# A change to a kernel

A Trainium2 kernel in raw Bass. Each change is traced through the code before it is run; then its result is given, and at the end why.

## The inputs

From the reference program:

~~~python
kernel_name = 'mk_lm_tower_d1_tok_ids256_r4_a0401b'
~~~

The reference program's inputs, by name, type and shape:

~~~text
x: int32 [1, 2048]
L0_tok_emb: float32 [64, 128]
L0_tok_pos: float32 [8, 128]
L0_tok_lw1: float32 [128, 256]
L0_tok_lb1: float32 [256]
L0_tok_lw2: float32 [256, 128]
L0_tok_lb2: float32 [128]
L0_tok_lln_g: float32 [128]
L0_tok_lln_b: float32 [128]
L0_tok_pool_w: float32 [128, 128]
L0_tok_pool_b: float32 [128]
L0_tok_msg_w1: float32 [256, 128]
L0_tok_msg_b1: float32 [128]
L0_tok_msg_w2: float32 [128, 128]
L0_tok_msg_b2: float32 [128]
L0_tok_upd_w1: float32 [256, 128]
L0_tok_upd_b1: float32 [128]
L0_tok_upd_w2: float32 [128, 128]
L0_tok_upd_b2: float32 [128]
L0_tok_mln_g: float32 [128]
L0_tok_mln_b: float32 [128]
L0_tok_bc_w: float32 [128, 128]
L0_tok_bc_b: float32 [128]
L0_tok_fln_g: float32 [128]
L0_tok_fln_b: float32 [128]
L0_tok_head_w: float32 [128, 64]
L0_attn_qkv_w: float32 [64, 192]
L0_attn_qkv_b: float32 [192]
L0_attn_proj_w: float32 [64, 64]
L0_attn_proj_b: float32 [64]
L0_attn_rpb_table: float32 [127, 8]
L0_ffn_W_fx: float32 [64, 512]
L0_ffn_b_fx: float32 [512]
L0_ffn_W_x: float32 [64, 512]
L0_ffn_b_x: float32 [512]
L0_ffn_W_slice: float32 [64, 64]
L0_ffn_b_slice: float32 [64]
L0_ffn_W_q: float32 [64, 64]
L0_ffn_W_k: float32 [64, 64]
L0_ffn_W_v: float32 [64, 64]
L0_ffn_W_out: float32 [512, 64]
L0_ffn_b_out: float32 [64]
L0_ffn_temperature: float32 [1, 8, 1, 1]
~~~

## The kernel

This version passes the check below. Parts that the changes do not touch are left out, as marked.

~~~python
from contextlib import ExitStack
import concourse.bass as bass
from concourse import mybir
ALU = mybir.AluOpType
ACT = mybir.ActivationFunctionType
F32 = mybir.dt.float32
BF16 = mybir.dt.bfloat16
I32 = mybir.dt.int32
AX = mybir.AxisListType
P = 128
T = 2048
V = 64
C = 8
D = 128
# ... lines 15 to 18 left out
H = 8
DH = V // H
BINS = 127
G = 64
DF = 64
TILES = T // P
SPAN = 512
SPANS = T // SPAN
# ... lines 27 to 32 left out
SHIFT_ROW = 64
PROBS = 6
VW = DH + 1
Q_PARTS = [0, 0, 0, 1, 1, 2]
K_PARTS = [0, 1, 2, 0, 1, 0]
ATT_STEPS = SPANS * 2 * TILES
# ... lines 39 to 55 left out
    for lo, hi, kind in segments(span, J):
# ... lines 57 to 70 left out
def tower(nc, ids_dram, line_in, packs, out):
    with ExitStack() as ctx:
        def sb(name, shape, dt=F32):
            return ctx.enter_context(nc.sbuf_tensor(name, shape, dt))
        pk = {}
        W = {}
        for name, pieces in PACKS.items():
            rows = DF if name == "small" else P
            pk[name] = sb("pack_" + name, [rows, sum(n for _, n in pieces)])
            at = 0
# ... lines 81 to 85 left out
        prob = sb("prob", [P, PROBS, 2, SPAN])
        hosts = {"wT": [wT[:, :, :].rearrange("p a t -> p (a t)"), 0],
                 "prob": [prob[:, :, :, :].rearrange("p a b t -> p (a b t)"), 0]}
        def carve(host, n):
            flat, at = hosts[host]
# ... lines 91 to 100 left out
        nat = wT[:, :, :].rearrange("p a t -> p (a t)")[:, 0:TILES * (P + V)].rearrange("p (t n) -> p t n", t=TILES)
# ... lines 102 to 115 left out
        st = sb("st", [P, TILES, 6])
        mv = sb("mv", [P, TILES, 2])
# ... lines 118 to 124 left out
        h1 = sb("h1", [P, TILES, V])
        xa = sb("xa", [P, TILES, P])
# ... lines 127 to 131 left out
        parts = sb("parts", [P, 2, 3, SPAN], BF16)
        squares = sb("squares", [P, P])
        bound = sb("bound", [P, 3 * H + 1])
        shift = sb("shift", [P, 8])
        shift_b = sb("shift_b", [P, 2], BF16)
        vals = sb("vals", [P, 3, TILES, H, VW])
        early_vals = vals[:, :, :, :, :].rearrange("p a t h d -> p (a t h d)")
        fxT = early_vals[0:DF, 0:H * P]
        gF = early_vals[0:DF, H * P:2 * H * P]
# ... lines 141 to 147 stand in the diff
        wc = sb("wc", [P, H * G])
        vo_fold = sb("vo_fold", [P, H * V])
        qk_fold = [pk["early"][:, 0:4 * P], pk["mlp"][:, 0:4 * P]]
        m8 = sb("m8", [P, 4, H])
# ... lines 152 to 158 left out
        sa = Pf[:, 2560:2816]
        saT = Pf[0:DF, 2816:3328]
        mo = Pf[:, 3328:3584].rearrange("p (a o) -> p a o", a=4)
        yT = Pf[:, 3584:4608].rearrange("p (b t) -> p b t", b=2)
# ... lines 163 to 176 stand in the diff
        y_mm y_ok y_T y_done out_done""".split()
        S = {n: ctx.enter_context(nc.semaphore(n)) for n in names}
        def chain(eng, name):
            n = [0]
            def link(ins):
                n[0] += 1
                ins.then_inc(S[name], 1)
                eng.wait_ge(S[name], n[0])
            return link
        def bank(b):
            return ps[:, b, :]
        steps = step_order()
        first = {}
        last = {}
# ... lines 191 to 201 stand in the diff
        def _(sp):
            sp.dma_start(pk["early"][:, :], packs["early"]).then_inc(S["early_in"], 16)
            for half in range(2):
                sp.dma_start(ids[half * V:(half + 1) * V, :], ids_dram[half].partition_broadcast(V)
                             ).then_inc(S["ids_in"], 16)
            sp.dma_start(pk["mlp"][:, :], packs["mlp"]).then_inc(S["mlp_in"], 16)
            sp.dma_start(pk["msg"][:, :], packs["msg"]).then_inc(S["msg_in"], 16)
            sp.dma_start(line[:, :], line_in).then_inc(S["line_in"], 16)
            sp.dma_start(pk["attn"][:, :], packs["attn"]).then_inc(S["attn_in"], 16)
            sp.dma_start(pk["ffn"][:, :], packs["ffn"]).then_inc(S["ffn_in"], 16)
            sp.dma_start(pk["small"][:, :], packs["small"]).then_inc(S["ffn_in"], 16)
            sp.dma_start(fxT, packs["fx"]).then_inc(S["fx_in"], 16)
            sp.wait_ge(S["line_exp"], 1)
            sp.dma_start(line_dram, line[:, :].unsqueeze(1).to_broadcast([H, P, STRIP])).then_inc(S["line_out"], 16)
            sp.wait_ge(S["line_out"], 16)
# ... lines 217 to 238 stand in the diff
                    load_queries(c)
            for c in range(2, SPANS):
                sp.wait_ge(S["scores"], (c - 1) * 2 * TILES * 2)
                load_queries(c)
            for pr in range(2):
                ts = slice(8 * pr, 8 * pr + 8)
                sp.wait_ge(S["y_done"], pr + 1)
                sp.dma_start(out.rearrange("b (t p) v -> p (b t) v", p=P)[:, ts, :], final[:, ts, :]
                             ).then_inc(S["out_done"], 16)
# ... lines 248 to 261 stand in the diff
                nc.gpsimd.tensor_copy(vals[:, 1 + kind, :, :, DH:VW],
                                      ends[:, kind, :].unsqueeze(1).unsqueeze(3).to_broadcast([P, TILES, H, 1])
                                      ).then_inc(S["vals_ok"], 1)
            for c in range(SPANS):
                pool.wait_ge(S["v_ok"], c + 1)
                for kind in range(2):
                    nc.gpsimd.tensor_tensor(vals[:, 1 + kind, 4 * c:4 * c + 4, :, 0:DH],
                                            vals[:, 0, 4 * c:4 * c + 4, :, 0:DH],
                                            ends[:, kind, :].unsqueeze(1).unsqueeze(3).to_broadcast([P, 4, H, DH]),
                                            ALU.mult).then_inc(S["vals_ok"], 1)
# ... lines 272 to 279 left out
        def _(pe):
            mm = nc.tensor.matmul
# ... lines 282 to 288 left out
            for k in range(2):
                mm(bank(1 + k), W["lw1"][:, k * D:(k + 1) * D], zt, start=True, stop=True).then_inc(S["hid_mm"], 1)
            pe.wait_ge(S["fold_in"], 1)
            mm(bank(6)[:, 0:D], W["msg_w2T"], W["upd_w1"][:, D:2 * D], start=True, stop=False, skip_group_check=True)
            mm(bank(6)[:, D:D + 1], W["upd_w1"][:, D:2 * D], W["msg_b2"], start=False, stop=False,
               skip_group_check=True)
            mm(bank(6)[:, 256:256 + V], W["center"], gained_head[:, :], start=False, stop=False,
               skip_group_check=True)
            mm(bank(6)[:, 384:384 + V], fln_b_wide[:, :], W["head_w"], start=False, stop=True,
               skip_group_check=True).then_inc(S["fold_mm"], 1)
# ... lines 299 to 310 left out
            mm(bank(5)[:, 0:N], W["pool_w"], mean_c[:, :], start=True, stop=True).then_inc(S["pool_mm"], 1)
            for r in range(ROUNDS):
                pe.wait_ge(S["hm_ok"], r + 1)
                mm(bank(1)[:, 0:N], W["msg_w1"][:, D:2 * D], hm[:, :], start=True, stop=True).then_inc(S["nbr_mm"], 1)
                mm(bank(0)[:, 0:N], W["msg_w1"][:, 0:D], hm[:, :], start=True, stop=True).then_inc(S["self_mm"], 1)
                mm(bank(2)[:, 0:N], W["upd_w1"][:, 0:D], hm[:, :], start=True, stop=False, skip_group_check=True)
                for b in range(2):
                    mm(bank(3)[:, b * D:(b + 1) * D], hm[:, b * P:(b + 1) * P], ident, start=(b == 0),
                       stop=False, skip_group_check=True)
# ... lines 320 to 325 stand in the diff
                    if r == 0 and j == 0:
                        pe.wait_ge(S["fold_ok"], 1)
                    t = mm(bank(2)[:, lo:N], msg_upd[:, :], gel[:, j, lo:N], start=False, stop=(j == DIST - 1),
                           skip_group_check=True)
                t.then_inc(S["upd_mm"], 1)
                pe.wait_ge(S["upd_ok"], r + 1)
                for b in range(2):
                    t = mm(bank(3)[:, b * D:(b + 1) * D], upd_g[:, b * P:(b + 1) * P], W["upd_w2"], start=False,
# ... lines 334 to 341 stand in the diff
                               start=(c % 2 == 0), stop=(c % 2 == 1), skip_group_check=True)
# ... lines 343 to 363 stand in the diff
                t.then_inc(S["zn_T"], 1)
            pe.wait_ge(S["hm_ok"], ROUNDS + 1)
            mm(bank(0)[:, 0:N], W["bc_w"], hm[:, :], start=True, stop=True).then_inc(S["bc_mm"], 1)
            pe.wait_ge(S["ends_in"], 1)
            mm(bank(4)[:, 0:2 * H], W["ones"][0:H, :], end_diag[:, :], start=True, stop=True).then_inc(S["ends_mm"], 1)
            cT = combT.rearrange("p n c -> p (n c)")
            for k in range(TILES):
                if k % 4 == 0:
                    pe.wait_ge(S["comb_ok"], k // 4 + 1)
                if k >= 4:
# ... lines 374 to 398 stand in the diff
                pe.wait_ge(S["xa_ok"], c + 1)
                if c >= 1:
                    pe.wait_ge(S["v_ok"], c)
                for s in range(4):
                    t = tr(bank(4)[:, s * P:(s + 1) * P], xa[:, 4 * c + s, :], ident)
                t.then_inc(S["x_T"], 1)
            def qkv(c):
                pe.wait_ge(S["xT_ok"], c + 1)
                if c >= 1:
                    pe.wait_ge(S["qk_ok"], 2 * c)
                mm(bank(5), W["qk_w"], xT[:, c * SPAN:(c + 1) * SPAN], start=True, stop=True).then_inc(S["qk_mm"], 1)
                for s in range(4):
                    t = mm(bank(4)[:, s * V:(s + 1) * V], xT[:, (4 * c + s) * P:(4 * c + s + 1) * P], W["v_w"],
                           start=(s == 0), stop=(s == 3), skip_group_check=True)
                t.then_inc(S["v_mm"], 1)
            rows_turned(0)
            qkv(0)
            pe.wait_ge(S["shift_ok"], 2)
            band_total = [0]
# ... lines 418 to 436 stand in the diff
                c, g, J = steps[n]
                grp = 2 * c + g
                if c == 0:
# ... lines 440 to 449 stand in the diff
                    pe.wait_ge(S["band_done"], band_total[0])
                for lo, hi, kind in segments(c, J):
                    for j in range(HG):
                        h = HG * g + j
                        s = (2 * n + j // 2) % PROBS
                        t = mm(ps[32 * j:32 * j + VW, 6 + g, lo:hi], vals[:, kind, J, h, :],
                               prob[:, s, j % 2, lo:hi], start=(n == first[grp] and lo == 0),
                               stop=(n == last[grp]),
                               skip_group_check=True)
                t.then_inc(S["pv_done"], 1)
            def turn(grp):
                pe.wait_ge(S["osb_ok"], grp + 1)
                for s in range(4):
                    t = tr(bank(6 + grp % 2)[:, s * P:(s + 1) * P], osb[:, grp % 2, s * P:(s + 1) * P], ident)
# ... lines 464 to 469 stand in the diff
            def projection(c, b):
                pe.wait_ge(S["aT_ok"], c + 1)
                for s in range(4):
                    t = mm(bank(b)[:, s * V:(s + 1) * V], xT[:, (4 * c + s) * P:(4 * c + s + 1) * P], W["proj_w"],
                           start=(s == 0), stop=(s == 3), skip_group_check=True)
                t.then_inc(S["proj_mm"], 1)
            def x2_turned(c, b):
# ... lines 477 to 480 left out
            def slice_logits(k, b, last_read):
                pe.wait_ge(S["x2T_ok"], k // 4 + 1)
                if last_read:
                    pe.wait_ge(S["slog_read"], last_read)
# ... lines 485 to 503 stand in the diff
            for c in range(1, SPANS):
                at(QKV_AT[c], rows_turned, c)
# ... lines 506 to 531 stand in the diff
            att_turned(c, 0)
            projection(c, 1)
            x2_turned(c, 2)
            for s in range(4):
                slice_logits(4 * c + s, 3 + s, 0)
# ... lines 537 to 544 stand in the diff
            t.then_inc(S["z_T2"], 1)
            pe.wait_ge(S["zT_ok"], 1)
            for h in range(H):
                t = mm(bank(5)[:, h * G:(h + 1) * G], qk_fold[h // 4][:, h % 4 * P:(h % 4 + 1) * P],
                       zT[:, h * G:(h + 1) * G], start=(h == 0), stop=(h == H - 1), skip_group_check=True)
# ... lines 550 to 561 left out
            pe.wait_ge(S["wT_ok"], TILES)
# ... lines 563 to 580 left out
            for pr in range(2):
                pe.wait_ge(S["y_ok"], pr + 1)
# ... lines 583 to 586 left out
        def _(dve):
            v = nc.vector
            link = chain(dve, "dve_step")
            def rsqrt(var, n):
                y, t, ve, vh = (rs[:, i, 0:n] for i in range(4))
                link(v.tensor_scalar(ve, var, EPS, None, ALU.add))
                v.tensor_scalar(vh, ve, -0.5, None, ALU.mult)
                link(v.tensor_scalar(rsi[:, 0:n], ve.bitcast(I32), 1, None, ALU.logical_shift_right))
                link(v.tensor_scalar(y.bitcast(I32), rsi[:, 0:n], -1.0, RSQRT_SEED, ALU.mult, ALU.add))
                for _ in range(3):
                    if n <= 2:
                        for i in range(n):
                            ins = v.tensor_scalar(t[:, i:i + 1], y[:, i:i + 1], y[:, i:i + 1], vh[:, i:i + 1],
                                                  ALU.mult, ALU.mult)
                        link(ins)
                    else:
                        link(v.tensor_tensor(t, y, y, ALU.mult))
                        link(v.tensor_tensor(t, t, vh, ALU.mult))
                    link(v.scalar_tensor_tensor(out=y, in0=t, scalar=1.5, in1=y, op0=ALU.add, op1=ALU.mult))
                return y
            def moments(tiles):
                for i, tile in enumerate(tiles):
                    ins = v.bn_stats(st[:, i, :], tile)
                link(ins)
                for i in range(len(tiles)):
                    ins = v.bn_aggr(mv[:, i, :], st[:, i, :])
                link(ins)
            dve.wait_ge(S["early_in"], 16)
            for a in range(PAIRS):
                ins = v.tensor_tensor(pos2[:, a, :], pos2[:, a, :], W["emb2"], ALU.add)
# ... lines 617 to 619 left out
            for a in range(PAIRS):
                ins = v.tensor_scalar(h0[:, a, :], pos2[:, a, :], mv[:, a, 0:1], y[:, a:a + 1], ALU.subtract, ALU.mult)
            ins.then_inc(S["z_ok"], 1)
            link(v.memset(onehot, 0.0))
            dve.wait_ge(S["z_T"], 1)
            v.tensor_scalar(zt, bank(0), W["lln_g"], W["lln_b"], ALU.mult, ALU.add).then_inc(S["zT_in"], 1)
            dve.wait_ge(S["ids_in"], 32)
            idv = ids.rearrange("p (a n) -> p a n", a=PAIRS)
            for half in range(2):
                q = slice(half * V, (half + 1) * V)
                ins = v.tensor_scalar(onehot[q, half:C:2, :], idv[q, :, :], W["vocab_id"][q, :], None, ALU.is_equal)
            ins.then_inc(S["sel_ok"], 1)
# ... lines 632 to 635 left out
            v.tensor_scalar(fln_b_wide[:, :], W["ones"], W["fln_b"], None, ALU.mult)
            v.tensor_scalar(gained_head[:, :], W["head_w"], W["fln_g"], None, ALU.mult).then_inc(S["fold_in"], 1)
# ... lines 638 to 646 left out
            v.tensor_copy(head_bias[:, :], bank(6)[:, 384:384 + V]).then_inc(S["fold_ok"], 1)
            dve.wait_ge(S["mean_mm"], 1)
            v.tensor_scalar(mean_c[:, :], bank(4)[:, 0:N], 1.0 / C, None, ALU.mult).then_inc(S["mean_ok"], 1)
            dve.wait_ge(S["pool_mm"], 1)
            v.tensor_scalar(hm[:, :], bank(5)[:, 0:N], W["pool_b"], None, ALU.add).then_inc(S["hm_ok"], 1)
            def softmax_shift():
                dve.wait_ge(S["sq_mm"], 1)
# ... lines 654 to 657 left out
                link(v.tensor_scalar(shift[:, 0:1], bound[:, 3 * H:3 * H + 1], -0.5 * (V + 1) * DH ** -0.5, None,
                                     ALU.mult))
                link(v.tensor_copy(shift_b[:, 0:1], shift[:, 0:1]))
                v.tensor_tensor(shift[:, 3:4], shift_b[:, 0:1], W["part_pick"][:, 0:1], ALU.mult)
                link(v.tensor_tensor(shift[:, 1:2], shift[:, 0:1], shift_b[:, 0:1], ALU.subtract))
                link(v.tensor_copy(shift_b[:, 1:2], shift[:, 1:2]))
# ... lines 664 to 676 stand in the diff
                link(v.tensor_copy(nbr[:, DIST - 1:DIST - 1 + N], bank(1)[:, 0:N]))
                dve.wait_ge(S["self_ok"], r + 1)
                if r >= 1:
                    dve.wait_ge(S["gel_raw"], DIST * r)
                for j in range(DIST):
                    v.tensor_tensor(pre[:, j, :], selfm[:, :], nbr[:, j:j + N], ALU.add).then_inc(S["pre_ok"], 1)
# ... lines 683 to 686 left out
                if r == 0:
                    dve.wait_ge(S["ffn_in"], 32)
# ... lines 689 to 691 left out
                if r == 1:
                    link(v.tensor_reduce(line_max[:, :], line[:, :], AX.X, ALU.max, negate=True))
                    v.tensor_scalar(line[:, :], line[:, :], line_max[:, 0:1], None, ALU.add).then_inc(S["line_ok"], 1)
# ... lines 695 to 699 left out
                for b in range(2):
                    ins = v.tensor_scalar(zn[:, b, :], bank(3)[:, b * D:(b + 1) * D], mv[:, b, 0:1], y[:, b:b + 1],
                                          ALU.subtract, ALU.mult)
                ins.then_inc(S["zn_ok"], 1)
# ... lines 704 to 712 left out
            dve.wait_ge(S["pick_ok"], 4)
            for c in range(SPANS):
                n0 = c * SPAN // C
                sl = combT[:, n0:n0 + SPAN // C, :]
                v.tensor_tensor(sl, sl, bcT[:, n0:n0 + SPAN // C].unsqueeze(2).to_broadcast([P, SPAN // C, C]),
                                ALU.add).then_inc(S["comb_ok"], 1)
# ... lines 719 to 739 stand in the diff
                y = rsqrt(mv[:, 0:m, 1], m)
                for i, k in enumerate(ks):
                    ins = v.tensor_scalar(xa[:, k, 0:V], h1[:, k, :], mv[:, i, 0:1], y[:, i:i + 1], ALU.subtract,
                                          ALU.mult)
                    if k % 4 == 3:
                        ins.then_inc(S["xa_ok"], 1)
            def bf16_parts(c):
                a, r_, pt = qk[:, c % 2, :], rest[:, c % 2, :], parts[:, c % 2, :, :]
                dve.wait_ge(S["qk_ok"], 2 * c + 2)
# ... lines 749 to 755 stand in the diff
            def read_out(grp):
                dve.wait_ge(S["pv_done"], last[grp] + 1)
                if grp >= 2:
                    dve.wait_ge(S["att_T"], grp - 1)
                v.tensor_copy(osb[:, grp % 2, :], bank(6 + grp % 2)).then_inc(S["osb_ok"], 1)
            def normalise(grp):
                c, g = grp // 2, grp % 2
                dve.wait_ge(S["att_T"], grp + 1)
# ... lines 764 to 766 left out
                v.tensor_tensor(a.rearrange("p s (j d) -> p s j d", j=HG), o[:, :, :, 0:DH],
                                rec[:, :, :].unsqueeze(3).to_broadcast([P, 4, HG, DH]), ALU.mult
                                ).then_inc(S["att_norm"], 1)
            def att_turned(c, b):
                dve.wait_ge(S["a_T"], c + 1)
                v.tensor_copy(xT[:, c * SPAN:(c + 1) * SPAN], bank(b)).then_inc(S["aT_ok"], 1)
            def second_norm(c, b, part):
# ... lines 774 to 780 left out
                else:
                    for s in range(4):
                        k = 4 * c + s
                        ins = v.tensor_scalar(xa[:, k, 0:V], h1[:, k, :], mv[:, s, 0:1], rs[:, 0, s:s + 1],
                                              ALU.subtract, ALU.mult)
                    ins.then_inc(S["xa2_ok"], 1)
            def x2_turned(c, b):
                dve.wait_ge(S["x2_T"], c + 1)
                v.tensor_copy(xT[:, c * SPAN:(c + 1) * SPAN], bank(b)).then_inc(S["x2T_ok"], 1)
            def slice_max(k, b):
# ... lines 791 to 795 left out
                v.tensor_tensor(wk, lg, m8[:, s, :].unsqueeze(2).to_broadcast([P, H, G]), ALU.subtract
                                ).then_inc(S["slog_read"], 1)
            def slice_sum(k):
# ... lines 799 to 803 left out
            def weights_turned(k, b):
                dve.wait_ge(S["w_T"], k + 1)
                v.tensor_copy(wT[:, :, k * P:(k + 1) * P], bank(b).rearrange("p (a t) -> p a t", a=4)
                              ).then_inc(S["wT_ok"], 1)
            def sums_read(c, b):
                dve.wait_ge(S["z_mm"], c + 1)
                sums = bank(b).rearrange("p (a d) -> p a d", a=4)[:, :, 0:V + 2]
                if c == 0:
                    ins = v.tensor_copy(z[:, :, :], sums)
                else:
                    ins = v.tensor_tensor(z[:, :, :], z[:, :, :], sums, ALU.add)
                ins.then_inc(S["z_read"], 1)
                dve.wait_ge(S["z_read"], c + 1)
            work = {}
            def at(n, f, *args):
                work.setdefault(n, []).append((f, args))
            for c in range(1, SPANS):
                at(QKV_AT[c] + 2, bf16_parts, c)
            for grp in range(2 * SPANS - 1):
                at(last[grp] + 1, read_out, grp)
# ... lines 824 to 839 stand in the diff
                    lo, hi, x0 = bd
                    for pr in range(2):
                        s = 2 * n + pr
                        h = HG * g + 2 * pr
                        dve.wait_ge(S["exp_done"], s + 1)
                        v.tensor_tensor(prob[:, s % PROBS, :, lo:hi], prob[:, s % PROBS, :, lo:hi],
                                        strip[:, h:h + 2, x0:x0 + hi - lo], ALU.mult).then_inc(S["band_done"], 1)
# ... lines 847 to 886 left out
            for pr in range(2):
                dve.wait_ge(S["y_T"], pr + 1)
# ... lines 889 to 891 left out
                v.tensor_tensor(fin, res, yv, ALU.add).then_inc(S["y_done"], 1)
        @block.scalar
        def _(act):
            a = nc.scalar.activation
            cp = nc.scalar.copy
# ... lines 897 to 900 left out
            for r in range(ROUNDS):
# ... lines 902 to 906 left out
                    act.wait_ge(S["pre_ok"], DIST * r + j + 1)
                    if r >= 1 and j == 0:
                        act.wait_ge(S["upd_mm"], r)
                    a(gel[:, j, :], pre[:, j, :], ACT.Gelu).then_inc(S["gel_raw"], 1)
# ... lines 911 to 916 stand in the diff
                        c = 4 * r + 2 * i
                        cp(combT[:, :, c:c + 2].rearrange("p n c -> p c n"),
                           bank(5 + i).rearrange("p (c n) -> p c n", c=2)).then_inc(S["pick_ok"], 1)
                if r == 0:
                    act.wait_ge(S["slice_mm"], 1)
                    act.wait_ge(S["temp_ok"], 1)
                    for h in range(H):
# ... lines 924 to 948 stand in the diff
            def qkv(c):
                act.wait_ge(S["qk_mm"], c + 1)
                if c >= 2:
                    act.wait_ge(S["parts_ok"], c - 1)
                    act.wait_ge(S["parts_out"], 48 * (c - 1))
                a(qk[:, c % 2, :], bank(5), ACT.Copy, scale=W["qk_scale"]).then_inc(S["qk_ok"], 1)
                a(parts[:, c % 2, 0, :], bank(5), ACT.Copy, scale=W["qk_scale"]).then_inc(S["qk_ok"], 1)
                act.wait_ge(S["v_mm"], c + 1)
                cp(vals[:, 0, 4 * c:4 * c + 4, :, 0:DH],
                   bank(4)[:, 0:4 * V].rearrange("p (t h d) -> p t h d", t=4, h=H)).then_inc(S["v_ok"], 1)
            rows_turned(0)
            qkv(0)
            def slice_exp(k):
                act.wait_ge(S["slog_read"], k + 1)
                a(wn[:, k % 4, :], wn[:, k % 4, :], ACT.Exp).then_inc(S["sexp"], 1)
            work = {}
            def at(n, f, *args):
                work.setdefault(n, []).append((f, args))
            for c in range(1, SPANS):
# ... lines 968 to 982 stand in the diff
                slice_exp(4 * (SPANS - 1) + s)
            for s in range(4):
                k = 4 * (SPANS - 1) + s
                act.wait_ge(S["w_T"], k + 1)
                cp(wT[:, :, k * P:(k + 1) * P], bank((0, 1, 2, 7)[s]).rearrange("p (a t) -> p a t", a=4)
                   ).then_inc(S["wT_ok"], 1)
            act.wait_ge(S["vof_mm"], 1)
            cp(vo, bank(6)[0:G, :]).then_inc(S["vof_ok"], 1)
            act.wait_ge(S["s_max"], 1)
            a(sa, sa, ACT.Exp, scale=DF ** -0.5).then_inc(S["s_exp"], 1)
            for pr in range(2):
                act.wait_ge(S["y_mm"], pr + 1)
                cp(yT[:, pr, :], bank(1 + pr)).then_inc(S["y_ok"], 1)
# ... lines 996 to 1067 left out
~~~

## The check

Each version is built for the chip and then run in the instruction-level simulator with its race detector on. The run must end, and the outputs must be finite and agree with the reference within bounds. A version can fail by a data race, a semaphore race, a deadlock, NaN or inf, wrong values, a read of memory that it has not written, or a refusal by the build. The simulator fills memory that was never written with NaN and refuses most reads of bytes that still belong to an earlier tile.

## Change 1, to the kernel above

~~~diff
--- before.py
+++ after.py
@@ -141,7 +141,7 @@
         w_vo = early_vals[0:DF, 2 * H * P:2 * H * P + H * V]
         w_qk = early_vals[0:DF, 2 * H * P + H * V:2 * H * P + H * V + DF]
         Qs = sb("Qs", [P, 2, H, SPAN], BF16)
-        Ks = sb("Ks", [P, H, T], BF16)
+        Ks = sb("Ks", [P, SPANS, H, SPAN], BF16)
         osb = sb("osb", [P, 2, SPAN])
         rec = sb("rec", [P, 4, HG])
         inv_temp = sb("inv_temp", [P, H])
@@ -163,14 +163,14 @@
         sm4 = Pf[:, 4608:4620]
         final = Pf[:, 4620:5644].rearrange("p (t v) -> p t v", t=TILES)
         ps = ctx.enter_context(nc.psum_tensor("ps", [P, 8, 512], F32))
-        parts_dram = nc.dram_tensor("parts_dram", (2 * H, 3, DH, T), BF16, kind="Internal").ap()
+        parts_dram = nc.dram_tensor("parts_dram", (SPANS, 3, DH, 2, H, SPAN), BF16, kind="Internal").ap()
         line_dram = nc.dram_tensor("line_dram", (H, P, STRIP), F32, kind="Internal").ap()
         names = """early_in ids_in mlp_in msg_in attn_in ffn_in line_in line_out strip_in
         dve_step pool_step z_ok z_T zT_in hid_mm hid_ok local_mm local_ok sel_ok mean_mm mean_ok pool_mm hm_ok
         fold_in fold_mm fold_ok nbr_mm self_mm self_ok pre_ok gel_raw gel_ok upd_mm upd_ok res_mm zn_ok zn_T
         pick_mm pick_ok slice_mm slice_ok vo_mm vo_ok temp_ok line_ok line_exp ends_in ends_mm ends_ok bc_mm comb_ok
         head_mm nat_ok xa_ok x_T xT_ok qk_mm v_mm qk_ok v_ok vals_ok parts_ok parts_out zero_ok
-        sq_ok sq_mm shift_ok fx_in qk2_mm qk2_ok gf_mm gf_ok fold2_mm fold2_ok
+        sq_ok sq_mm shift_val shift_ok fx_in qk2_mm qk2_ok gf_mm gf_ok fold2_mm fold2_ok
         k_in0 k_in1 k_in2 k_in3 q_in0 q_in1 q_in2 q_in3 scores exp_done band_done pv_done osb_ok att_T att_norm
         a_T aT_ok proj_mm xa2_ok x2_T x2T_ok slog_mm slog_read sexp w_ok w_T wT_ok z_mm z_read
         sexp_sum z_div z_T2 zT_ok u_mm u_ok vof_mm vof_ok s_mm s_max s_exp s_ok s_T sT_ok m_mm m_ok
@@ -191,11 +191,7 @@
         for n, (c, g, J) in enumerate(steps):
             first.setdefault(2 * c + g, n)
             last[2 * c + g] = n
-        EARLY = 2 * 24
-        pair = [s % 2 if s < EARLY else s % 3 for s in range(2 * ATT_STEPS)]
-        user = [max((u for u in range(max(0, s - 4), s) if pair[u] == pair[s]), default=None)
-                for s in range(2 * ATT_STEPS)]
-        QKV_AT = [None, 0, 2, 5]
+        QKV_AT = [None, 1, 4, 7]
         BASE = [2 * TILES * (c + 1) for c in range(SPANS)]
         block = ctx.enter_context(nc.Block())
         @block.sync
@@ -217,22 +213,23 @@
             sp.dma_start(strip[:, :, :], bass.AP(line_dram.tensor, P - 1, [[STRIP - 1, P], [P * STRIP, H], [1, BAND]])
                          ).then_inc(S["strip_in"], 16)
             sp.wait_ge(S["zero_ok"], 3)
-            q_rows, k_rows = (parts_dram[side * H:(side + 1) * H].rearrange("h a d t -> (a d) h t")
-                              for side in range(2))
             def load_queries(c):
-                for slot, part in enumerate(Q_PARTS):
-                    sp.dma_start(Qs[slot * DH:(slot + 1) * DH, c % 2, :, :],
-                                 q_rows[part * DH:(part + 1) * DH, :, c * SPAN:(c + 1) * SPAN]
-                                 ).then_inc(S[f"q_in{c}"], 16)
+                at = 0
+                for part, run in ((0, 3), (1, 2), (2, 1)):
+                    sp.dma_start(Qs[at * DH:(at + run) * DH, c % 2, :, :].rearrange("p h t -> p (h t)"),
+                                 parts_dram[c, part, :, 0].rearrange("d h t -> d (h t)").unsqueeze(0)
+                                 .to_broadcast([run, DH, H * SPAN])).then_inc(S[f"q_in{c}"], 16)
+                    at += run
             for c in range(SPANS):
                 sp.wait_ge(S["parts_ok"], c + 1)
-                cs = slice(c * SPAN, (c + 1) * SPAN)
                 for part in range(3):
-                    sp.dma_start(parts_dram[:, part, :, cs], parts[:, c % 2, part, :]).then_inc(S["parts_out"], 16)
+                    sp.dma_start(parts_dram[c, part].rearrange("d s h t -> (s h) d t"), parts[:, c % 2, part, :]
+                                 ).then_inc(S["parts_out"], 16)
                 sp.wait_ge(S["parts_out"], 48 * (c + 1))
                 at = 0
                 for run in (3, 2, 1):
-                    sp.dma_start(Ks[at * DH:(at + run) * DH, :, cs], k_rows[0:run * DH, :, cs]
+                    sp.dma_start(Ks[at * DH:(at + run) * DH, c, :, :].rearrange("p h t -> p (h t)"),
+                                 parts_dram[c, 0:run, :, 1].rearrange("a d h t -> (a d) (h t)")
                                  ).then_inc(S[f"k_in{c}"], 16)
                     at += run
                 if c < 2:
@@ -248,14 +245,22 @@
             sp.wait_ge(S["out_done"], 32)
         @block.gpsimd
         def _(pool):
-            nc.gpsimd.memset(Ks[:, :, :].rearrange("p h t -> p (h t)").bitcast(F32), 0.0).then_inc(S["zero_ok"], 1)
+            nc.gpsimd.memset(Ks[:, :, :, :].rearrange("p c h t -> p (c h t)").bitcast(F32), 0.0).then_inc(S["zero_ok"], 1)
             pool.wait_ge(S["zero_ok"], 1)
-            nc.gpsimd.memset(Ks[SHIFT_ROW:SHIFT_ROW + 32, :, :], 1.0).then_inc(S["zero_ok"], 1)
+            nc.gpsimd.memset(Ks[SHIFT_ROW:SHIFT_ROW + 32, :, :, :], 1.0).then_inc(S["zero_ok"], 1)
             pool.wait_ge(S["zero_ok"], 2)
             nc.gpsimd.memset(Qs[:, :, :, :].rearrange("p b h t -> p (b h t)").bitcast(F32), 0.0
                              ).then_inc(S["zero_ok"], 1)
+            nc.gpsimd.memset(xa[:, :, V + 1:P], 0.0).then_inc(S["zero_ok"], 1)
+            nc.gpsimd.memset(xa[:, :, V:V + 1], 1.0).then_inc(S["zero_ok"], 1)
             pool.wait_ge(S["attn_in"], 16)
             nc.gpsimd.tensor_tensor(squares[:, :], W["qk_w"], W["qk_w"], ALU.mult).then_inc(S["sq_ok"], 1)
+            pool.wait_ge(S["shift_val"], 1)
+            for b in range(2):
+                nc.gpsimd.tensor_scalar(Qs[SHIFT_ROW:SHIFT_ROW + 32, b, :, :].rearrange("p h t -> p (h t)"),
+                                        Ks[SHIFT_ROW:SHIFT_ROW + 32, 0, :, :].rearrange("p h t -> p (h t)"),
+                                        shift[SHIFT_ROW:SHIFT_ROW + 32, 5:6], None, ALU.mult).then_inc(S["shift_ok"], 1)
+            pool.wait_ge(S["shift_ok"], 2)
             pool.wait_ge(S["ends_ok"], 1)
             pool.wait_ge(S["fold2_ok"], 3)
             for kind in range(2):
@@ -320,6 +325,26 @@
                 for b in range(2):
                     mm(bank(3)[:, b * D:(b + 1) * D], W["ones"], W["upd_b2row"], start=False, stop=False,
                        skip_group_check=True)
+                if r == 0:
+                    pe.wait_ge(S["ffn_in"], 32)
+                    pe.wait_ge(S["fold_ok"], 1)
+                    mm(bank(5)[0:DF, :], W["w_vT"], W["w_out"], start=True, stop=True).then_inc(S["vo_mm"], 1)
+                    mm(bank(6)[0:DF, 0:DF], W["w_qT"], W["w_kT"], start=True, stop=True).then_inc(S["qk2_mm"], 1)
+                if r == 1:
+                    pe.wait_ge(S["sq_ok"], 1)
+                    pe.wait_ge(S["slice_ok"], H)
+                    mm(bank(7)[:, 0:P], W["ones"], squares[:, :], start=True, stop=True).then_inc(S["sq_mm"], 1)
+                    pe.wait_ge(S["fx_in"], 16)
+                    pe.wait_ge(S["pick_ok"], 2)
+                    for i in range(2):
+                        mm(bank(5 + i)[0:DF, :], w_qk, fxT[:, i * 4 * P:(i + 1) * 4 * P], start=True, stop=True
+                           ).then_inc(S["gf_mm"], 1)
+                if r == 2:
+                    pe.wait_ge(S["pick_ok"], 4)
+                    for h in range(H):
+                        t = mm(bank(5)[:, h * V:(h + 1) * V], fxT[:, h * P:(h + 1) * P], w_vo[:, h * V:(h + 1) * V],
+                               start=(h == 0), stop=(h == H - 1), skip_group_check=True)
+                    t.then_inc(S["fold2_mm"], 1)
                 for j in range(DIST):
                     lo = DIST - 1 - j
                     pe.wait_ge(S["gel_ok"], DIST * r + j + 1)
@@ -334,8 +359,11 @@
                            stop=(b == 1), skip_group_check=True)
                 t.then_inc(S["res_mm"], 1)
                 if r < 2:
-                    if r == 1:
-                        pe.wait_ge(S["pick_ok"], 2)
+                    if r == 0:
+                        pe.wait_ge(S["vo_ok"], 1)
+                        pe.wait_ge(S["qk2_ok"], 1)
+                    else:
+                        pe.wait_ge(S["gf_ok"], 2)
                     for c in range(4 * r, 4 * r + 4):
                         b = 5 + (c // 2) % 2
                         t = mm(bank(b)[:, (c % 2) * N:(c % 2 + 1) * N], local[:, c // 2, :], onehot[:, c, :],
@@ -343,21 +371,19 @@
                         if c % 2:
                             t.then_inc(S["pick_mm"], 1)
                 if r == 0:
-                    pe.wait_ge(S["ffn_in"], 32)
                     for a in range(4):
                         mm(bank(7)[:, a * 2 * G:(a + 1) * 2 * G], W["wxT"][:, a * P:(a + 1) * P], W["slice2"],
                            start=(a == 0), stop=False, skip_group_check=True)
                     mm(bank(7), ident, W["b_slice8"], start=False, stop=True, skip_group_check=True
                        ).then_inc(S["slice_mm"], 1)
-                if r == 1:
-                    pe.wait_ge(S["sq_ok"], 1)
-                    pe.wait_ge(S["slice_ok"], H)
-                    mm(bank(7)[:, 0:P], W["ones"], squares[:, :], start=True, stop=True).then_inc(S["sq_mm"], 1)
                 if r == 2:
-                    pe.wait_ge(S["pick_ok"], 3)
-                    mm(bank(5)[0:DF, :], W["w_vT"], W["w_out"], start=True, stop=True).then_inc(S["vo_mm"], 1)
-                    pe.wait_ge(S["pick_ok"], 4)
-                    mm(bank(6)[0:DF, 0:DF], W["w_qT"], W["w_kT"], start=True, stop=True).then_inc(S["qk2_mm"], 1)
+                    pe.wait_ge(S["shift_val"], 1)
+                    for h in range(H):
+                        t = mm(bank(6 + h // 4)[:, h % 4 * P:(h % 4 + 1) * P], gF[:, h * P:(h + 1) * P],
+                               fxT[:, h * P:(h + 1) * P], start=(h % 4 == 0), stop=(h % 4 == 3),
+                               skip_group_check=True)
+                        if h % 4 == 3:
+                            t.then_inc(S["fold2_mm"], 1)
                 pe.wait_ge(S["zn_ok"], r + 1)
                 for b in range(2):
                     t = tr(bank(4)[:, b * P:(b + 1) * P], zn[:, b, :], ident)
@@ -374,25 +400,6 @@
                     pe.wait_ge(S["nat_ok"], k - 3)
                 mm(bank(k % 4)[:, 0:P + V], cT[:, k * P:(k + 1) * P], head_rhs[:, :], start=True, stop=True
                    ).then_inc(S["head_mm"], 1)
-                if k == 3:
-                    pe.wait_ge(S["fx_in"], 16)
-                    pe.wait_ge(S["vo_ok"], 1)
-                    pe.wait_ge(S["qk2_ok"], 1)
-                    for i in range(2):
-                        mm(bank(6 + i)[0:DF, :], w_qk, fxT[:, i * 4 * P:(i + 1) * 4 * P], start=True, stop=True
-                           ).then_inc(S["gf_mm"], 1)
-                    for h in range(H):
-                        t = mm(bank(5)[:, h * V:(h + 1) * V], fxT[:, h * P:(h + 1) * P], w_vo[:, h * V:(h + 1) * V],
-                               start=(h == 0), stop=(h == H - 1), skip_group_check=True)
-                    t.then_inc(S["fold2_mm"], 1)
-                if k == 7:
-                    pe.wait_ge(S["gf_ok"], 2)
-                    for h in range(H):
-                        t = mm(bank(6 + h // 4)[:, h % 4 * P:(h % 4 + 1) * P], gF[:, h * P:(h + 1) * P],
-                               fxT[:, h * P:(h + 1) * P], start=(h % 4 == 0), stop=(h % 4 == 3),
-                               skip_group_check=True)
-                        if h % 4 == 3:
-                            t.then_inc(S["fold2_mm"], 1)
             pe.wait_ge(S["attn_in"], 16)
             pe.wait_ge(S["fold2_ok"], 3)
             def rows_turned(c):
@@ -418,19 +425,16 @@
             def scores(n):
                 c, g, J = steps[n]
                 if n == first[2 * c]:
-                    pe.wait_ge(S[f"q_in{c}"], 16 * 6)
+                    pe.wait_ge(S[f"q_in{c}"], 16 * 3)
                 if c == 0:
                     pe.wait_ge(S[f"k_in{J // 4}"], 16 * 3)
-                if 2 * n == EARLY:
-                    pe.wait_ge(S["v_ok"], SPANS)
-                    pe.wait_ge(S["qk_ok"], 2 * SPANS)
                 for pr in range(2):
                     s = 2 * n + pr
-                    if user[s] is not None:
-                        pe.wait_ge(S["exp_done"], user[s] + 1)
+                    if s >= 2:
+                        pe.wait_ge(S["exp_done"], s - 1)
                     for i in range(2):
                         h = HG * g + 2 * pr + i
-                        t = mm(bank(2 * pair[s] + i), Ks[:, h, J * P:(J + 1) * P], Qs[:, c % 2, h, :],
+                        t = mm(bank(2 * pr + i), Ks[:, J // 4, h, J % 4 * P:(J % 4 + 1) * P], Qs[:, c % 2, h, :],
                                start=True, stop=True)
                     t.then_inc(S["scores"], 1)
             def values(n):
@@ -440,10 +444,6 @@
                     pe.wait_ge(S["vals_ok"], 2 + 2 * (J // 4 + 1))
                 if n == first[grp] and grp >= 2:
                     pe.wait_ge(S["att_norm"], grp - 1)
-                    if grp % 2 and grp >= 3:
-                        pe.wait_ge(S["slog_read"], 4 * (grp // 2))
-                    if grp % 2 == 0 and grp >= 4:
-                        pe.wait_ge(S["z_read"], grp // 2 - 1)
                 pe.wait_ge(S["exp_done"], 2 * n + 2)
                 if band(c, J):
                     band_total[0] += 2
@@ -464,6 +464,12 @@
                 t.then_inc(S["att_T"], 1)
             def att_turned(c, b):
                 pe.wait_ge(S["att_norm"], 2 * c + 2)
+                if c == 0:
+                    pe.wait_ge(S["v_ok"], SPANS)
+                    pe.wait_ge(S["qk_ok"], 2 * SPANS)
+                else:
+                    pe.wait_ge(S["wT_ok"], 4 * c)
+                    pe.wait_ge(S["z_read"], c)
                 for s in range(4):
                     t = tr(bank(b)[:, s * P:(s + 1) * P], att[:, 4 * c + s, :], ident)
                 t.then_inc(S["a_T"], 1)
@@ -485,19 +491,20 @@
                 mm(bank(b), xT[:, k * P:(k + 1) * P], wc[:, :], start=True, stop=True).then_inc(S["slog_mm"], 1)
             def weights_turned(k, b, last_read):
                 pe.wait_ge(S["w_ok"], k + 1)
+                pe.wait_ge(S["slog_read"], 4 * (k // 4) + 4)
                 if last_read:
                     pe.wait_ge(S["wT_ok"], last_read)
                 for a in range(4):
                     t = tr(bank(b)[:, a * P:(a + 1) * P], wn[:, k % 4, a * P:(a + 1) * P], ident)
                 t.then_inc(S["w_T"], 1)
-            def slice_sums(c, b, half):
-                for s in (2 * half, 2 * half + 1):
+            def slice_sums(c, b):
+                pe.wait_ge(S["wT_ok"], 4 * c + 4 if c < SPANS - 1 else 4 * c)
+                for s in range(4):
                     for a in range(4):
                         t = mm(bank(b)[:, a * P:a * P + V + 2], wn[:, s, a * P:(a + 1) * P],
                                xa[:, 4 * c + s, 0:V + 2], start=(s == 0 and a == 0), stop=(s == 3 and a == 3),
                                skip_group_check=True)
-                if half:
-                    t.then_inc(S["z_mm"], 1)
+                t.then_inc(S["z_mm"], 1)
             work = {}
             def at(n, f, *args):
                 work.setdefault(n, []).append((f, args))
@@ -506,26 +513,24 @@
                 at(QKV_AT[c] + 1, qkv, c)
             for c in range(SPANS - 1):
                 b0 = BASE[c]
-                at(b0 + 3, att_turned, c, 7)
-                at(b0 + 5, projection, c, 7)
-                at(b0 + 11, x2_turned, c, 7)
+                at(b0 + 4, att_turned, c, 4)
+                at(b0 + 6, projection, c, 5)
+                at(b0 + 12, x2_turned, c, 4)
+                for s, n in enumerate((14, 15, 17, 18)):
+                    k = 4 * c + s
+                    at(b0 + n, slice_logits, k, 5 - s % 2, k - 1 if s >= 2 else 0)
                 for s in range(4):
-                    at(b0 + 13 + s, slice_logits, 4 * c + s, 7, 4 * c + s)
-                    at(b0 + 21 + 2 * s, weights_turned, 4 * c + s, 6, 4 * c + s)
-                at(b0 + 28, slice_sums, c, 6, 0)
-                at(b0 + 29, slice_sums, c, 6, 1)
+                    k = 4 * c + s
+                    at(b0 + 22 + 2 * s, weights_turned, k, 5 - s % 2, k - 1 if s >= 2 else 0)
+                at(b0 + 31, slice_sums, c, 5)
             for grp in range(2 * SPANS - 1):
-                at(last[grp] + 2, turn, grp)
+                at(last[grp] + 3, turn, grp)
             for n in range(ATT_STEPS + 1):
                 if n < ATT_STEPS:
                     scores(n)
                 if n >= 1:
                     values(n - 1)
                 for f, args in work.get(n, ()):
-                    if f is weights_turned and args[0] % 4 == 0:
-                        pe.wait_ge(S["att_norm"], 2 * (args[0] // 4) + 3)
-                    if f is slice_sums and args[2] == 0:
-                        pe.wait_ge(S["wT_ok"], 4 * args[0] + 4)
                     f(*args)
             c = SPANS - 1
             turn(2 * SPANS - 1)
@@ -537,8 +542,7 @@
             for s in range(4):
                 weights_turned(4 * c + s, (0, 1, 2, 7)[s], 0)
             pe.wait_ge(S["slog_read"], TILES)
-            slice_sums(c, 3, 0)
-            slice_sums(c, 3, 1)
+            slice_sums(c, 3)
             pe.wait_ge(S["z_div"], 1)
             for a in range(4):
                 t = tr(bank(4)[0:V + 2, a * P:(a + 1) * P], z[:, a, :], ident)
@@ -664,13 +668,8 @@
                 link(v.tensor_tensor(shift[:, 2:3], shift[:, 1:2], shift_b[:, 1:2], ALU.subtract))
                 link(v.scalar_tensor_tensor(out=shift[:, 4:5], in0=shift_b[:, 1:2], scalar=W["part_pick"][:, 1:2],
                                             in1=shift[:, 3:4], op0=ALU.mult, op1=ALU.add))
-                link(v.scalar_tensor_tensor(out=shift[:, 5:6], in0=shift[:, 2:3], scalar=W["part_pick"][:, 2:3],
-                                            in1=shift[:, 4:5], op0=ALU.mult, op1=ALU.add))
-                dve.wait_ge(S["zero_ok"], 3)
-                for b in range(2):
-                    v.tensor_scalar(Qs[SHIFT_ROW:SHIFT_ROW + 32, b, :, :].rearrange("p h t -> p (h t)"),
-                                    Ks[SHIFT_ROW:SHIFT_ROW + 32, 0:2, :].rearrange("p h t -> p (h t)"),
-                                    shift[SHIFT_ROW:SHIFT_ROW + 32, 5:6], None, ALU.mult).then_inc(S["shift_ok"], 1)
+                v.scalar_tensor_tensor(out=shift[:, 5:6], in0=shift[:, 2:3], scalar=W["part_pick"][:, 2:3],
+                                       in1=shift[:, 4:5], op0=ALU.mult, op1=ALU.add).then_inc(S["shift_val"], 1)
             fix = W["count_fix"].rearrange("p (j n) -> p j n", j=DIST)
             for r in range(ROUNDS):
                 dve.wait_ge(S["nbr_mm"], r + 1)
@@ -719,21 +718,20 @@
             dve.wait_ge(S["ends_mm"], 1)
             v.tensor_copy(ends[:, :, :].rearrange("p a h -> p (a h)"), bank(4)[:, 0:2 * H]).then_inc(S["ends_ok"], 1)
             dve.wait_ge(S["fold2_ok"], 3)
-            v.memset(xa[:, :, V + 1:P], 0.0)
-            v.memset(xa[:, :, V:V + 1], 1.0)
             v.memset(vals[:, 0, :, :, DH:VW], 1.0)
+            def comb_moments(ks):
+                for k in ks:
+                    dve.wait_ge(S["nat_ok"], k + 1)
+                    ins = v.bn_stats(st[:, k, :], nat[:, k, 0:P])
+                link(ins)
+                for k in ks:
+                    ins = v.bn_aggr(mv[:, k, :], st[:, k, :])
+                link(ins)
             def first_norm(ks):
-                m = len(ks)
-                for i, k in enumerate(ks):
-                    dve.wait_ge(S["nat_ok"], k + 1)
-                    ins = v.bn_stats(st[:, i, :], nat[:, k, 0:P])
-                link(ins)
-                for i in range(m):
-                    ins = v.bn_aggr(mv[:, i, :], st[:, i, :])
-                link(ins)
-                y = rsqrt(mv[:, 0:m, 1], m)
-                for i, k in enumerate(ks):
-                    ins = v.scalar_tensor_tensor(out=h1[:, k, :], in0=nat[:, k, P:P + V], scalar=y[:, i:i + 1],
+                lo, m = ks[0], len(ks)
+                y = rsqrt(mv[:, lo:lo + m, 1], m)
+                for k in ks:
+                    ins = v.scalar_tensor_tensor(out=h1[:, k, :], in0=nat[:, k, P:P + V], scalar=y[:, k - lo:k - lo + 1],
                                                  in1=head_bias[:, :], op0=ALU.mult, op1=ALU.add)
                 link(ins)
                 moments([h1[:, k, :] for k in ks])
@@ -749,7 +747,9 @@
                 link(v.tensor_tensor(r_, a, pt[:, 0, :], ALU.subtract))
                 link(v.tensor_copy(pt[:, 1, :], r_))
                 v.tensor_tensor(pt[:, 2, :], r_, pt[:, 1, :], ALU.subtract).then_inc(S["parts_ok"], 1)
-            first_norm(range(0, 4))
+            comb_moments(range(4))
+            first_norm(range(4))
+            comb_moments(range(4, TILES))
             bf16_parts(0)
             first_norm(range(4, TILES))
             dve.wait_ge(S["strip_in"], 16)
@@ -824,16 +824,18 @@
                 at(last[grp] + 3, normalise, grp)
             for c in range(SPANS - 1):
                 b0 = BASE[c]
-                at(b0 + 4, att_turned, c, 7)
-                at(b0 + 6, second_norm, c, 7, 0)
-                at(b0 + 8, second_norm, c, 7, 1)
-                at(b0 + 10, second_norm, c, 7, 2)
-                at(b0 + 12, x2_turned, c, 7)
-                for s in range(4):
-                    at(b0 + 14 + s, slice_max, 4 * c + s, 7)
-                    at(b0 + 16 + s, slice_sum, 4 * c + s)
-                    at(b0 + 22 + 2 * s, weights_turned, 4 * c + s, 6)
-                at(b0 + 30, sums_read, c, 6)
+                at(b0 + 4, att_turned, c, 4)
+                at(b0 + 6, second_norm, c, 5, 0)
+                at(b0 + 8, second_norm, c, 5, 1)
+                at(b0 + 10, second_norm, c, 5, 2)
+                at(b0 + 12, x2_turned, c, 4)
+                for s, n in enumerate((15, 16, 18, 20)):
+                    at(b0 + n, slice_max, 4 * c + s, 5 - s % 2)
+                for s, n in enumerate((19, 21, 22, 24)):
+                    at(b0 + n, slice_sum, 4 * c + s)
+                for s, n in enumerate((24, 26, 28, 30)):
+                    at(b0 + n, weights_turned, 4 * c + s, 5 - s % 2)
+                at(b0 + 31, sums_read, c, 5)
             for n, (c, g, J) in enumerate(steps):
                 bd = band(c, J)
                 if bd:
@@ -911,6 +913,15 @@
                 act.wait_ge(S["upd_mm"], r + 1)
                 act.wait_ge(S["fold_ok"], 1)
                 a(upd_g[:, :], bank(2)[:, 0:N], ACT.Gelu, bias=upd_bias[:, 0:1]).then_inc(S["upd_ok"], 1)
+                if r == 0:
+                    act.wait_ge(S["vo_mm"], 1)
+                    cp(w_vo, bank(5)[0:DF, :]).then_inc(S["vo_ok"], 1)
+                    act.wait_ge(S["qk2_mm"], 1)
+                    cp(w_qk, bank(6)[0:DF, 0:DF]).then_inc(S["qk2_ok"], 1)
+                if r == 1:
+                    for i in range(2):
+                        act.wait_ge(S["gf_mm"], i + 1)
+                        cp(gF[:, i * 4 * P:(i + 1) * 4 * P], bank(5 + i)[0:DF, :]).then_inc(S["gf_ok"], 1)
                 if r < 2:
                     for i in range(2):
                         act.wait_ge(S["pick_mm"], 2 * r + i + 1)
@@ -924,25 +935,14 @@
                         a(wc[:, h * G:(h + 1) * G], bank(7)[:, h * G:(h + 1) * G], ACT.Copy,
                           scale=inv_temp[:, h:h + 1]).then_inc(S["slice_ok"], 1)
                 if r == 2:
-                    act.wait_ge(S["vo_mm"], 1)
-                    cp(w_vo, bank(5)[0:DF, :]).then_inc(S["vo_ok"], 1)
-                    act.wait_ge(S["qk2_mm"], 1)
-                    cp(w_qk, bank(6)[0:DF, 0:DF]).then_inc(S["qk2_ok"], 1)
+                    for i, dst in enumerate([vo_fold[:, :]] + qk_fold):
+                        act.wait_ge(S["fold2_mm"], 1 + i)
+                        cp(dst, bank(5 + i)).then_inc(S["fold2_ok"], 1)
             act.wait_ge(S["line_ok"], 1)
             a(line[:, :], line[:, :], ACT.Exp).then_inc(S["line_exp"], 1)
             for k in range(TILES):
                 act.wait_ge(S["head_mm"], k + 1)
                 cp(nat[:, k, :], bank(k % 4)[:, 0:P + V]).then_inc(S["nat_ok"], 1)
-                if k == 5:
-                    for i in range(2):
-                        act.wait_ge(S["gf_mm"], i + 1)
-                        cp(gF[:, i * 4 * P:(i + 1) * 4 * P], bank(6 + i)[0:DF, :]).then_inc(S["gf_ok"], 1)
-                    act.wait_ge(S["fold2_mm"], 1)
-                    cp(vo_fold[:, :], bank(5)).then_inc(S["fold2_ok"], 1)
-                if k == 9:
-                    for i in range(2):
-                        act.wait_ge(S["fold2_mm"], 2 + i)
-                        cp(qk_fold[i], bank(6 + i)).then_inc(S["fold2_ok"], 1)
             def rows_turned(c):
                 act.wait_ge(S["x_T"], c + 1)
                 cp(xT[:, c * SPAN:(c + 1) * SPAN], bank(4)).then_inc(S["xT_ok"], 1)
@@ -968,15 +968,15 @@
                 at(QKV_AT[c], rows_turned, c)
                 at(QKV_AT[c] + 1, qkv, c)
             for c in range(SPANS - 1):
-                for s in range(4):
-                    at(BASE[c] + 15 + s, slice_exp, 4 * c + s)
+                for s, n in enumerate((17, 18, 20, 22)):
+                    at(BASE[c] + n, slice_exp, 4 * c + s)
             for n in range(ATT_STEPS):
-                for s in (2 * n, 2 * n + 1):
+                for pr in range(2):
+                    s = 2 * n + pr
                     act.wait_ge(S["scores"], s + 1)
                     if s >= PROBS:
                         act.wait_ge(S["pv_done"], (s - PROBS) // 2 + 1)
-                    b = 2 * pair[s]
-                    a(prob[:, s % PROBS, :, :], ps[:, b:b + 2, :], ACT.Exp).then_inc(S["exp_done"], 1)
+                    a(prob[:, s % PROBS, :, :], ps[:, 2 * pr:2 * pr + 2, :], ACT.Exp).then_inc(S["exp_done"], 1)
                 for f, args in work.get(n, ()):
                     f(*args)
             for s in range(4):
~~~

### Trace

1. The hunks in order.
   - `Ks` becomes [P, SPANS, H, SPAN] and `parts_dram` (SPANS, 3, DH, 2, H, SPAN). Semaphore `shift_val` is added.
   - `pair`/`user` go, and `QKV_AT` becomes 1, 4, 7.
   - Query loads drop from six to three per span, and the part stores and key loads are re-indexed.
   - Pool gains two `xa` memsets and the two `Qs` shift rows.
   - PE moves the vo, qk2, gf and fold2 matmuls into rounds 0 to 2 (banks 5, 6, 7). `sq_mm` moves up in round 1.
   - Scores use banks 0-3 only, and the output-side work moves from banks 6/7 to 4/5 with new waits. `turn` moves to last+3.
   - DVE loses the shift rows and `xa` memsets, and `first_norm` is split.
   - DVE/ACT slots move, and ACT copies for the folds move into the rounds.

2. DMA indices. The store view `"d s h t -> (s h) d t"` has s step H*SPAN and h step SPAN, so (s h) merges: 16 x 8 x 512 against 128 x 512, partition = 64*side + 8*h + d.
   - Keys: `[c, 0:run, :, 1]` merges (a d) with d step 2*H*SPAN and a step 8 times that. Runs 3, 2, 1 give parts 0,1,2,0,1,0 = `K_PARTS`.
   - Queries: runs 3, 2, 1 of parts 0, 1, 2 give `Q_PARTS`, and the source repeats, not the destination. Rows are 8*512 = 4096 on both sides.
   - Three increments of 16 meet `16 * 3`. The `parts_out` wait at 48(c+1) stands before every reader.

3. Shift rows. Does Pool read `shift` too early? `shift_val` rides on the final write of `shift[:, 5:6]`, and Pool waits for 1. `Ks[64:96, 0]` has 4096 elements, as has each `Qs` target. Key DMAs write rows 0-47 only, so they never touch the rows read.
   - Pool no longer waits `zero_ok` 3 before rewriting Qs rows. Closing chain: memset Qs, then `squares` with `sq_ok` on the same Pool, PE `wait_ge(sq_ok, 1)`, `sq_mm`, DVE, `shift_val`. The Trainium skill gives each Q7 core its own 16 partitions and in-order work, so a finished `squares` implies the finished memset.
   - A bf16 input with an fp32 column scalar in SBUF touches no PSUM, which is what Pool cannot reach.

4. `xa` columns V to 127 now come from Pool with nobody waiting `zero_ok` 5. PE reads them in `rows_turned`, long after its `sq_ok` wait, and the memsets precede `squares` on Pool. DVE writes only 0:V. SP's wait for 3 is met by the Qs memset, since counts 4 and 5 follow it in Pool order.

5. Round 0. Bank 5 held the pool result, read before `hm_ok` 1. Bank 6 is guarded by `fold_ok`. ACT copies after its own `upd_ok`; PE asks for `vo_ok` and `qk2_ok` only after waiting `upd_ok` and issuing `res_mm`. No cycle, and picks overwrite banks 5/6 after those waits.
   - Round 1: gf waits `pick_ok` 2 and `fx_in`; the picks wait `gf_ok` 2. `slice_ok` H was incremented by ACT in round 0.
   - Round 2: bank 5 waits `pick_ok` 4, bank 7 waits `shift_val`. Fold2 counts are 1, 2, 3 into banks 5, 6, 7, matching `bank(5 + i)`.

6. Can `shift_val` deadlock round 2? PE waits it before `zn_T` of round 2. DVE must run `softmax_shift()` before needing that `zn_T`. The call's line is left out. `sq_mm` is available from round 1, so nothing printed forms a cycle.

7. `qk_fold` now overwrites `pk["early"][:, 0:512]` and `pk["mlp"][:, 0:512]` in round 2 rather than at k = 9. `bc_w` and `ones` are read afterwards. PACKS is left out, so whether they lie there cannot be shown. `w_vo`, `w_qk`, `fxT`, `gF` share `vals`, and vals writers wait `fold2_ok` 3, after every reader.

8. `comb_moments(range(4, 16))` fills st/mv slots 4-15. `first_norm(range(4))` had finished with 0-3. Later `rsqrt(mv[:, 4:16, 1], 12)` is read, h1 is linked, and only then does `moments` rewrite 0-11. Index `k - lo` runs 0-11. The wait for `nat_ok` 16 needs only `comb_ok` increments already issued.

9. Scores: s uses banks 2pr, 2pr+1, last used by s-2; `exp_done` >= s-1 is exactly that. For s = 0, banks 0-3 held head results, and PE's `xT_ok` wait follows all ACT nat copies in its FIFO.
   - `QKV_AT` 1: PE turns at 1, qkv at 2, DVE parts at 3. The others give DVE 6 and 9. J//4 = 1, 2, 3 within one group cannot come before steps 4, 8, 12.

10. Banks 4/5 for c = 0, b0 = 32. `att_turned` (36) waits `v_ok` 4 and `qk_ok` 8. Projection in 5 follows `aT_ok`; `x2_turned` in 4 also follows it.
    - Logits k = 0..3 use 5, 4, 5, 4 at 46, 47, 49, 50; k = 2 waits `slog_read` 1 and k = 3 waits 2, with DVE maxima at 47, 48.
    - Exps are at 49, 50, 52, 54; sums at 51, 53, 54, 56; PE turns at 54, 56, 58, 60; DVE copies at 56, 58, 60, 62. Turn k = 2 waits `wT_ok` 1, available at 56.
    - `slice_sums` at 63 waits `wT_ok` 4 (62). DVE `sums_read` at 63 gives `z_read` 1, awaited by the next `att_turned` with `wT_ok` 4.
    - For c = 2 the last slot is 96+31 = 127, inside both loops. The tail's waits `wT_ok` 12 and `z_read` 3 are then reachable. `slice_sums(3, 3)` reuses bank 3 after `slog_read` 16.

11. `turn` at last+3: `values(first[2])` = values(32) runs at n = 33 before that step's work and needs `att_norm` 1. It holds if last[0] <= 29; grouped order gives 15 (turn 18), blocks of four give 27 (turn 30). Strict alternation would give 30 and a cycle. `step_order` is left out, so no fault is shown. For grp 1, last = 31, turn at 34, before `att_turned` at 36.

12. No printed line yields a fault. The riskiest new access is the Qs shift-row rewrite on Pool, closed by the `sq_ok` to `shift_val` chain. Left-out layout and step order keep some risk of wrong values or deadlock. The forecast is a pass.

Verdict before the run: it passes the check (chance of passing: 75 in 100).

### Result

The version passed the check.

## Why change 1 passed

A near version failed with a data race:

~~~text
RaceCondition: Serialization hazard (Pool instruction with Q7 core 0 reading SBUF partitions 64-79 then Pool instruction with Q7 core 4 reading SBUF partitions 64-79): the earlier instruction is Pool instruction #13 and engine Pool is only synchronized with Pool instructions through #11 when the current instruction issues; two Q7 cores both reading, or both writing, the same 16 SBUF partitions at the same time can corrupt data and hang the Pool engine (seen on trn2 hardware). Make the Pool engine wait for the earlier instruction's completion before it issues the current one.
Earlier instruction:
[cut]
~~~

From that version to this one:

~~~diff
--- before.py
+++ after.py
@@ -261,4 +261,5 @@
                                         Ks[SHIFT_ROW:SHIFT_ROW + 32, 0, :, :].rearrange("p h t -> p (h t)"),
                                         shift[SHIFT_ROW:SHIFT_ROW + 32, 5:6], None, ALU.mult).then_inc(S["shift_ok"], 1)
+            pool.wait_ge(S["shift_ok"], 2)
             pool.wait_ge(S["ends_ok"], 1)
             pool.wait_ge(S["fold2_ok"], 3)
~~~

The easiest place to break is the work moved onto Pool. The two `tensor_scalar` instructions read `Ks` and `shift` and write `Qs`, all from partition `SHIFT_ROW`, 64. By the settled core rule, cores count from the operand's start, so core 0 serves partitions 64-79. The following `tensor_copy` into `vals` reads `ends` from partition 0, where core 4 serves 64-79. Both cores would read the same 16 partitions.

The GPSIMD page says consecutive Pool instructions are no barrier between Q7 cores. The message adds that two cores both reading one group is itself a hazard. `pool.wait_ge(S["shift_ok"], 2)` makes both writes complete first. The near version differs only by that line. Its other waits, `ends_ok` and `fold2_ok`, do not depend on `shift_ok`, so Pool stayed "only synchronized with Pool instructions through #11". The message's instruction text is cut, but the printed Pool code leaves one pair: only the shift-row `tensor_scalar` instructions read with core 0 on partitions 64-79, and the next Pool instruction, the first `vals` copy, reads them with core 4.

On the earlier side, `squares` raises `sq_ok`, PE waits for it before `sq_mm`, DVE waits for `sq_mm`, and its last write raises `shift_val`, for which Pool waits. Pool work up to `squares` is therefore complete before the cores change partitions.

On a chip. No chip run of this version is shown, and a pass in the simulator leaves that open.

The trace in hindsight. No step closed the decisive pair. Step 3 proved the order before the shift-row writes, and step 12 named that as the closing chain. Neither examined the `vals` copies after them or the `shift_ok` wait. The pass was forecast without the reason the near version exposes.

Step 3 is false in "Pool no longer waits `zero_ok` 3 before rewriting Qs rows". DVE did that rewrite and held `dve.wait_ge(S["zero_ok"], 3)`; Pool had no such wait. Its replacement chain is sound.

Steps 6, 7, 9 and 11 rested on left-out lines: the place of the call, the pack layout and the step order. The pass settles in the simulator that these cause no deadlock or out-of-bounds value error under this check.

To carry over. When a Pool instruction starting at a nonzero partition is added, map Q7 cores from each operand's start for it and for the Pool instructions before and after it, not only its neighbours.
